# A change to a kernel

A Trainium2 kernel in raw Bass. Each change is traced through the code before it is run; then its result is given, and at the end why.

## The inputs

From the reference program:

~~~python
kernel_name = 'mk_gnn_resnorm_d2_gnn_r32_423d06'
~~~

The reference program's inputs, by name, type and shape:

~~~text
x: float32 [50000, 128]
src: int32 [50000]
dst: int32 [50000]
edge_attr_64: float32 [50000, 64]
L0_gnn_W_edge: float32 [128, 128]
L0_gnn_b_edge: float32 [128]
L0_gnn_W_agg: float32 [256, 128]
L0_gnn_b_agg: float32 [128]
L1_gnn_Wq: float32 [128, 128]
L1_gnn_bq: float32 [128]
L1_gnn_Wk: float32 [128, 128]
L1_gnn_bk: float32 [128]
L1_gnn_Wv: float32 [128, 128]
L1_gnn_bv: float32 [128]
L1_gnn_We: float32 [64, 128]
L1_gnn_Wskip: float32 [128, 128]
L1_gnn_bskip: float32 [128]
L1_gnn_g1: float32 [128]
L1_gnn_b1: float32 [128]
L1_gnn_g2: float32 [128]
L1_gnn_b2: float32 [128]
L1_gnn_Wf1: float32 [128, 512]
L1_gnn_bf1: float32 [512]
L1_gnn_Wf2: float32 [512, 128]
L1_gnn_bf2: float32 [128]
~~~

## The kernel

This version passes the check below. Parts that the changes do not touch are left out, as marked.

~~~python
import concourse.bass as bass
from concourse import mybir
from contextlib import ExitStack
F32 = mybir.dt.float32
BF16 = mybir.dt.bfloat16
I32 = mybir.dt.int32
ALU = mybir.AluOpType
ACT = mybir.ActivationFunctionType
AXX = mybir.AxisListType.X
P = 128
N = 50000
E = 50000
D = 128
ED = 64
H = 8
C = D // H
F = 4 * D
LAYERS = 3
T = 4
GR = T * P
# ... lines 21 to 25 left out
DEEP = 4
# ... lines 27 to 30 left out
PARTS = 3
# ... lines 32 to 39 left out
BIG = 3.0e38
# ... lines 41 to 43 left out
def reached(eng, sem, count, base=0):
    if isinstance(count, int) and count <= 0:
        return
    eng.wait_ge(sem, base + count)
    if eng.engine == mybir.EngineType.SP:
        eng.nop(nofuse=True)
def aligned(eng, start, end):
    return eng.bass.Fori(start, end, engines=[eng.engine], head_slot={eng.engine: 0})
# ... lines 52 to 58 left out
        def do(lag, step):
            if 0 <= n + lag < NG:
                step(n + lag, (n + lag) % ring, (n + lag) // ring)
# ... lines 62 to 73 left out
class Core:
    def __init__(self, nc, ctx):
# ... lines 76 to 81 left out
        self.same_row = dram("same_row", [1, NP + 1], BF16)
# ... lines 83 to 98 left out
        self.ident = ctx.enter_context(nc.sbuf_tensor("ident", [P, P], F32))
        self.earlier = ctx.enter_context(nc.sbuf_tensor("earlier", [P, P], BF16))
# ... lines 101 to 103 left out
        self.bank = [ctx.enter_context(nc.psum_tensor(f"bank{b}", [P, 512], F32)) for b in range(8)]
# ... lines 105 to 126 left out
def make_identity(core):
    nc = core.nc
    done = core.sem("mask_step")
    with nc.Block() as block:
        @block.gpsimd
        def _(pool):
# ... lines 133 to 139 left out
            pool.affine_select(out=core.ident[:, :], in_=core.ident[:, :], compare_op=ALU.not_equal, fill=1.0,
                               base=0, pattern=[[-1, P]], channel_multiplier=1).then_inc(done, 1)
            pool.affine_select(out=core.earlier[:, :], in_=core.earlier[:, :], compare_op=ALU.is_gt, fill=0.0,
                               base=0, pattern=[[1, P]], channel_multiplier=-1).then_inc(done, 1)
            pool.affine_select(out=core.not_earlier[:, :], in_=core.not_earlier[:, :], compare_op=ALU.is_ge, fill=0.0,
                               base=0, pattern=[[-1, P]], channel_multiplier=1).then_inc(done, 1)
def sort_by_window(core, dst, src, x, W_edge, b_edge, W_agg):
    nc, bank = core.nc, core.bank
    with ExitStack() as s:
        def sb(name, shape, dt=F32):
            return s.enter_context(nc.sbuf_tensor(name, shape, dt))
        def two(name, shape, dt=F32):
            return [sb(f"{name}{k}", shape, dt) for k in range(2)]
# ... lines 153 to 155 left out
        same, first0 = sb("so_same", [P, T, P], BF16), sb("so_first0", [1, 1], BF16)
# ... lines 157 to 294 left out
        with nc.Block() as block:
# ... lines 296 to 323 left out
            def _(dve):
# ... lines 325 to 344 left out
                def low_parts(g, k, i):
                    rows, left = (z.rearrange("p (t f) -> p t f", t=T) for z in (bank[6 + k][:, :], rest[:, :]))
# ... lines 347 to 445 left out
def window_tables(core):
    nc = core.nc
    with ExitStack() as s:
        def sb(nm, shape, dt):
            return s.enter_context(nc.sbuf_tensor("wt_" + nm, shape, dt))
# ... lines 451 to 496 left out
def last_edges(core):
    nc, bank = core.nc, core.bank
    with ExitStack() as s:
        def sb(nm, shape, dt=F32):
            return s.enter_context(nc.sbuf_tensor("le_" + nm, shape, dt))
# ... lines 502 to 528 left out
def message_passing(core, W_edge, b_edge, W_agg, b_agg):
    nc, bank = core.nc, core.bank
    agg_bank, edge_bank, msg_bank = ([bank[2 * n + k][:, 0:W] for k in range(2)] for n in range(3))
    with ExitStack() as s:
        def sb(name, shape, dt=F32):
            return s.enter_context(nc.sbuf_tensor(name, shape, dt))
# ... lines 535 to 554 left out
                def do(lag, step):
                    if 0 <= n + lag < NW:
                        step(n + lag, (n + lag) % ring, (n + lag) // ring)
# ... lines 558 to 578 left out
        with nc.Block() as block:
            @block.sync
            def _(sp):
# ... lines 582 to 587 left out
                for layer in range(LAYERS - 1):
# ... lines 589 to 595 left out
                    def store_messages(n):
                        reached(sp, m_ok, wins + n + 1)
                        rows = to[n // 2 * GR:n // 2 * GR + GR, :].rearrange("(p k) f -> p k f", k=T)[:, n % 2 * 2:n % 2 * 2 + 2, :]
# ... lines 599 to 644 left out
            def _(pe):
                pe.wait_ge(wts, 5 * 16)
                for layer in range(LAYERS - 1):
# ... lines 648 to 654 left out
                    def sum_edges(n, r, j):
                        def more(i, at):
                            pe.wait_ge(tile_in, layer * NT + i + 2)
                            pe.wait_ge(more_hot_ok[layer], at + 1)
                            add_tile(r % 2, i + 1, more_hot[:, bass.ds((at & 1) * W, W)]).then_inc(tile_mm[layer], 1)
# ... lines 660 to 686 left out
            def _(act):
                act.wait_ge(wts, 5 * 16)
                for layer in range(LAYERS - 1):
                    wins, turns_done = layer * NW, layer * (NW // RING)
                    def close_block(n, r, j):
                        act.wait_ge(win_mm, wins + n + 1)
                        reached(act, h_st[r % RING], 16 * (turns_done + j * (MSGS // RING) + r // RING))
                        nc.scalar.activation(h_out[r % RING][:, :], agg_bank[r % 2], ACT.Relu, bias=bias_agg[:, 0:1]).then_inc(h_ok, 1)
                    def edge_relu(n, r, j):
                        act.wait_ge(u_mm, wins + n + 1)
                        nc.scalar.activation(msg_c[r % 2][:, :], edge_bank[r % 2], ACT.Relu, bias=bias_edge[:, 0:1]).then_inc(u_ok, 1)
                    def hi_part(n, r, j):
                        act.wait_ge(m_mm, wins + n + 1)
                        reached(act, m_st[r], 16 * (layer * m_uses[r] + j))
                        nc.scalar.activation(msg_out[:, r, :, 0, :], msg_bank[r % 2].rearrange("p (k f) -> p k f", k=2), ACT.Copy).then_inc(hi_ok, 1)
                    def mid_part(n, r, j):
                        act.wait_ge(rest_ok, wins + n + 1)
                        nc.scalar.activation(msg_out[:, r, :, 1, :], rest[r % 2][:, :].rearrange("p (k f) -> p k f", k=2), ACT.Copy).then_inc(mid_ok, 1)
# ... lines 705 to 711 left out
            def _(dve):
                nc.vector.tensor_scalar(first_col[:, :], core.digits[:, 0:NW], float(W), None, ALU.mult).then_inc(tabs_ok, 1)
# ... lines 714 to 716 left out
                for layer in range(LAYERS - 1):
# ... lines 718 to 721 left out
                    def hots(n, r, j):
                        def more(i, at):
                            dve.wait_ge(tile_mm[layer], at + n + 1)
                            hot(more_hot[:, bass.ds((at & 1) * W, W)], n, i + 1).then_inc(more_hot_ok[layer], 1)
# ... lines 726 to 731 left out
                    def rest_part(n, r, j):
                        rows, left = (x.rearrange("p (k f) -> p k f", k=2) for x in (msg_bank[r % 2], rest[r % 2][:, :]))
                        dve.wait_ge(hi_ok, wins + n + 1)
                        reached(dve, m_ok, wins + n - 1)
                        nc.vector.tensor_tensor(left, rows, msg_out[:, r, :, 0, :], ALU.subtract).then_inc(rest_ok, 1)
                    def low_part(n, r, j):
                        left = rest[r % 2][:, :].rearrange("p (k f) -> p k f", k=2)
                        dve.wait_ge(mid_ok, wins + n + 1)
                        nc.vector.tensor_tensor(msg_out[:, r, :, 2, :], left, msg_out[:, r, :, 1, :], ALU.subtract).then_inc(m_ok, 1)
# ... lines 741 to 747 left out
        last = nc.vector.bn_stats(stats[:, t, :], rows[:, t, :])
    last.then_inc(chain, 1)
    dve.wait_ge(chain, at + 1)
    dve.nop(nofuse=True)
    for t in range(T):
        last = nc.vector.bn_aggr(moments[:, t, :], stats[:, t, :])
    return last
def inverse_deviation(nc, pool, chain, at, moments, eps_var, half, out):
    pool.nop(nofuse=True)
    nc.gpsimd.tensor_scalar(eps_var[:, :], moments[:, :, 1], EPS, None, ALU.add).then_inc(chain, 1)
    pool.wait_ge(chain, at + 1)
    return nc.gpsimd.tensor_tensor(out[:, :], eps_var[:, :], half[:, :], ALU.pow)
def bias_parts(core, dve, chain, at, src, rest, hi, mid, parts):
# ... lines 761 to 763 left out
    nc.vector.tensor_tensor(rest, src, hi, ALU.subtract).then_inc(chain, 1)
    nc.vector.tensor_scalar(parts, hi, core.ident[0:PARTS, 0:1], None, ALU.mult).then_inc(chain, 1)
# ... lines 766 to 768 left out
    nc.vector.tensor_tensor(rest, rest, mid, ALU.subtract).then_inc(chain, 1)
    nc.vector.scalar_tensor_tensor(out=parts, in0=mid, scalar=core.ident[0:PARTS, 1:2], in1=parts, op0=ALU.mult, op1=ALU.add).then_inc(chain, 1)
    dve.wait_ge(chain, at + 6)
    nc.vector.scalar_tensor_tensor(out=parts, in0=rest, scalar=core.ident[0:PARTS, 2:3], in1=parts, op0=ALU.mult, op1=ALU.add).then_inc(chain, 1)
    return at + 7
def last_layer(core, W_agg, b_agg, x, w, b):
    nc, bank, ident = core.nc, core.bank, core.ident
    NPJ, HOTS, TURN, BY_ACT = 4 * D, 8, 8, 2
    Q = TURN // 2
    rows_bank, x1_bank, proj_bank = bank[2:4], bank[0], [bank[1], bank[4], bank[5], bank[7]]
    count_bank = bank[6][0:NG, :]
    with ExitStack() as s:
        def sb(name, shape, dt=F32):
            return s.enter_context(nc.sbuf_tensor("ll_" + name, shape, dt))
# ... lines 783 to 785 left out
        weights, bias, proj_parts = sb("weights", [D, NPJ]), sb("bias", [P, NPJ]), sb("proj_parts", [PARTS, NPJ], BF16)
# ... lines 787 to 797 left out
        root, inv, square, rstd, shift = (many(Q, n, [P, T]) for n in ("root", "inv", "square", "rstd", "shift"))
# ... lines 799 to 810 left out
        def rows(t, g):
# ... lines 812 to 814 left out
                def do(lag, step):
                    if 0 <= n + lag < NW:
                        step(n + lag, (n + lag) % TURN, (n + lag) // TURN)
# ... lines 818 to 845 left out
        def _(sp):
            sp.dma_start(w_agg_h[:, :], W_agg[D:2 * D, :]).then_inc(wts, 16)
            for t in range(T):
                sp.dma_start(agg_bias[:, t, :], b_agg.partition_broadcast(PARTS)).then_inc(wts, 16)
            for n, name in enumerate(("Wk", "Wv", "Wq", "Wskip")):
                sp.dma_start(weights[:, n * D:(n + 1) * D], w[name]).then_inc(wts, 16)
            for n, name in enumerate(("bk", "bv", "bq", "bskip")):
                sp.dma_start(bias[:, n * D:(n + 1) * D], b[name].partition_broadcast(P)).then_inc(wts, 16)
            sp.dma_start(b2[:, :], b["b2"].partition_broadcast(P)).then_inc(wts, 16)
            def load_h(n):
                sp.dma_start(h_in[n % RING][:, :], core.h_cols[:, n * W:(n + 1) * W]).then_inc(h_ld[n % RING], 16)
            def load_x(g):
                if g == NG - 1:
                    sp.dma_start(x_in[g % Q][0:LAST, :, :], x[g * GR:N, :].rearrange("(p k) f -> p k f", k=T)).then_inc(x_ld[g % Q], 16)
                else:
                    sp.dma_start(x_in[g % Q][:, :, :], rows(x, g)).then_inc(x_ld[g % Q], 16)
            def store(g):
                k = g % 2
                reached(sp, xb2_ok, g + 1)
                sp.dma_start(rows(core.x1_rows, g), x1_b2[k][:, :, :]).then_inc(st_x1[k], 16)
                reached(sp, by_act, BY_ACT * (g + 1))
                reached(sp, by_dve, (T - BY_ACT) * (g + 1))
                sp.dma_start(rows(core.kv_rows, g), proj[k][:, :, 0:2 * D]).then_inc(st[k], 16)
                sp.dma_start(rows(core.q_rows, g), proj[k][:, :, 2 * D:3 * D]).then_inc(st[k], 16)
                sp.dma_start(rows(core.skip_rows, g), proj[k][:, :, 3 * D:4 * D]).then_inc(st[k], 16)
# ... lines 871 to 886 left out
        def _(pool):
# ... lines 888 to 890 left out
            for c in range(NT // CHUNK):
# ... lines 892 to 898 left out
                for i in range(c * CHUNK, (c + 1) * CHUNK):
                    r, q = i % TILES, c % (TILES // CHUNK)
                    pool.indirect_dma_start(gathered[:, r * PARTS * D:(r + 1) * PARTS * D], None, core.msg_rows[(LAYERS - 1) % 2],
                                            bass.IndirectOffsetOnAxis(ap=core.other_idx[:, i:i + 1], axis=0)).then_inc(g_in[q], 16)
# ... lines 903 to 907 left out
        def _(pe):
# ... lines 909 to 912 left out
            def add_tile(r, i, hot):
                at = (i & (TILES - 1)) * (PARTS * D)
                for half in range(2):
                    to = rows_bank[r // 2 % 2][:, (r % 2 * 2 + half) * P:(r % 2 * 2 + half + 1) * P]
                    for d in range(PARTS):
                        product = nc.tensor.matmul(to, hot(half), gathered[:, bass.ds(at + d * D, D)], start=False, stop=True, skip_group_check=True)
                return product
            def sum_edges(n, r, j):
                def more(i, at):
                    pe.wait_ge(tile_in, i + 2)
                    pe.wait_ge(more_hot_ok, at + 1)
                    add_tile(r, i + 1, lambda half: more_hot[:, bass.ds((at & 1) * W + half * P, P)]).then_inc(tile_mm, 1)
# ... lines 925 to 946 left out
            def turn_x1(g, q, j):
                pe.wait_ge(x1_ok, g + 1)
                reached(pe, cols_ok, g)
                for t in range(T):
                    last = nc.tensor.transpose(x1_bank[:, t * P:(t + 1) * P], x1[q][:, t, :], ident[:, :])
# ... lines 952 to 969 left out
        def _(act):
            act.wait_ge(zero_ok, 2)
            def roots(g, q, j):
                act.wait_ge(mom_ok, g + 1)
                reached(act, rstd_ok, g - Q + 1)
                nc.scalar.activation(root[q][:, :], moments[q][:, :, 1], ACT.Sqrt, bias=eps_col[:, 0:1], scale=0.25).then_inc(root_ok, 1)
            def normalize(g, q, j):
# ... lines 977 to 979 left out
                for t in range(T):
                    last = nc.scalar.activation(x1[q][:, t, :], y[q][:, t, :], ACT.Identity, bias=shift[q][:, t:t + 1], scale=rstd[q][:, t:t + 1])
                last.then_inc(x1_ok, 1)
            def x1_columns(g, q, j):
                act.wait_ge(x1_t, g + 1)
                reached(act, mm, T * (g - 1))
                nc.scalar.activation(x1_cols[q % 2][:, :], x1_bank[:, :], ACT.Copy).then_inc(cols_ok, 1)
            def evict(g, q, j):
                reached(act, st[q % 2], 48 * (2 * j + q // 2))
                for t in range(T - BY_ACT, T):
                    act.wait_ge(mm, T * g + t + 1)
                    nc.scalar.activation(proj[q % 2][:, t, :], proj_bank[t][:, :], ACT.Copy).then_inc(by_act, 1)
# ... lines 992 to 998 left out
        def _(dve):
            nc.vector.memset(zero_cols[:, :], 0.0).then_inc(zero_ok, 1)
            nc.vector.memset(eps_col[:, :], 0.25 * EPS).then_inc(zero_ok, 1)
            nc.vector.tensor_scalar(first_col[:, :], core.digits[:, 0:NW], float(W), None, ALU.mult).then_inc(tabs_ok, 1)
            dve.sem_inc(tile_mm, 1)
            dve.wait_ge(wts, 14 * 16)
            nc.vector.tensor_tensor(weights[:, 3 * D:4 * D], weights[:, 3 * D:4 * D], ident[:, :], ALU.add).then_inc(parts_c, 1)
            at = bias_parts(core, dve, parts_c, 1, agg_bias[:, :, :].rearrange("a t f -> a (t f)"), part_rest[:, :], part_hi[:, :], part_mid[:, :], agg_parts[:, :])
            dve.wait_ge(parts_c, at)
            bias_parts(core, dve, parts_c, at, bias[0:PARTS, :], part_rest[:, :], part_hi[:, :], part_mid[:, :], proj_parts[:, :])
            dve.wait_ge(tabs_ok, 1)
            def hot(to, n, i):
                return nc.vector.tensor_scalar(to, core.digits[:, :], first_col[:, bass.ds(n, 1)], core.column[:, bass.ds(i, 1)],
                                               ALU.add, ALU.is_equal)
            def hots(n, r, j):
                def more(i, at):
                    dve.wait_ge(tile_mm, at + n + 1)
                    hot(more_hot[:, bass.ds((at & 1) * W, W)], n, i + 1).then_inc(more_hot_ok, 1)
# ... lines 1017 to 1022 left out
            def target_hots(n, r, j):
                reached(dve, dst_mm, n - RING + 1)
                for t in range(2):
                    nc.vector.tensor_scalar(lo_hot[r % RING][:, t, :], core.digits[:, :], core.dst_lo[:, bass.ds(2 * n + t, 1)], None, ALU.is_equal)
                    made = nc.vector.tensor_scalar(hi_hot[r % RING][:, t, :], core.digits[:, 0:NW], core.dst_hi[:, bass.ds(2 * n + t, 1)], None, ALU.is_equal)
                made.then_inc(dst_hot_ok, 1)
            def add_rows(g, q, j):
# ... lines 1030 to 1033 left out
                nc.vector.scalar_tensor_tensor(out=y[q][:, :, :], in0=rows_bank[q % 2][:, :].rearrange("p (t f) -> p t f", t=T), scalar=0.0,
                                               in1=x_in[q][:, :, :], op0=ALU.max, op1=ALU.add).then_inc(y_ok, 1)
                dve.wait_ge(y_ok, g + 1)
                norm_stats(nc, dve, stat_c, g, y[q], stats[q], moments[q]).then_inc(mom_ok, 1)
            def deviations(g, q, j):
                dve.wait_ge(root_ok, g + 1)
                nc.vector.reciprocal(inv[q][:, :], root[q][:, :]).then_inc(rstd_c, 1)
                dve.wait_ge(rstd_c, 4 * g + 1)
                nc.vector.scalar_tensor_tensor(out=square[q][:, :], in0=moments[q][:, :, 1], scalar=EPS, in1=inv[q][:, :],
                                               op0=ALU.add, op1=ALU.mult).then_inc(rstd_c, 1)
                dve.wait_ge(rstd_c, 4 * g + 2)
                nc.vector.scalar_tensor_tensor(out=inv[q][:, :], in0=square[q][:, :], scalar=0.25, in1=root[q][:, :],
                                               op0=ALU.mult, op1=ALU.add).then_inc(rstd_c, 1)
                dve.wait_ge(rstd_c, 4 * g + 3)
                nc.vector.reciprocal(rstd[q][:, :], inv[q][:, :]).then_inc(rstd_c, 1)
                dve.wait_ge(rstd_c, 4 * g + 4)
                nc.vector.scalar_tensor_tensor(out=shift[q][:, :], in0=moments[q][:, :, 0], scalar=-1.0, in1=rstd[q][:, :],
                                               op0=ALU.mult, op1=ALU.mult).then_inc(rstd_ok, 1)
            def add_b2(g, q, j):
                dve.wait_ge(x1_ok, g + 1)
                reached(dve, st_x1[q % 2], 16 * (2 * j + q // 2))
                nc.vector.tensor_tensor(x1_b2[q % 2][:, :, :], x1[q][:, :, :], b2[:, :].unsqueeze(1).broadcast_to([P, T, D]), ALU.add).then_inc(xb2_ok, 1)
            def add_biases(g, q, j):
                reached(dve, st[q % 2], 48 * (2 * j + q // 2))
                for t in range(T - BY_ACT):
                    dve.wait_ge(mm, T * g + t + 1)
                    nc.vector.tensor_tensor(proj[q % 2][:, t, :], proj_bank[t][:, :], bias[:, :], ALU.add).then_inc(by_dve, 1)
            def turn(do):
                do(-3, group(add_rows))
                do(-6, group(deviations))
                do(-8, group(add_b2))
                do(-10, group(add_biases))
                do(0, hots)
                do(0, target_hots)
            blocks(dve, turn)
            dve.wait_ge(dst_mm, NW)
            nc.vector.tensor_copy(core.dst_count[0:NG, :], count_bank).then_inc(tabs_ok, 1)
def attention(core, edge_attr, We):
    nc, bank, ident = core.nc, core.bank, core.ident
    with ExitStack() as s:
        def sb(name, shape, dt=F32):
            return s.enter_context(nc.sbuf_tensor(name, shape, dt))
        def two(name, shape, dt=F32):
# ... lines 1077 to 1102 stand in the diff
                "weight_transposed", "decay_product", "decay_rows_ready", "weighted_ready", "weighted_transposed", "den_ready",
                "num_ready", "sums_transposed", "den_guarded", "inverse_ready", "rows_ready"))
        block = s.enter_context(nc.Block())
# ... lines 1106 to 1112 stand in the diff
                if isinstance(g, int) and g == NG - 1:
                    whole, rest = (E - g * GR) // P, (E - g * GR) % P
                    sp.dma_start(attr[k][0:rest, whole, :], edge_attr[g * GR + whole * P:E, :]).then_inc(rest_in, 16)
                    sp.wait_ge(rest_in, 16)
                    sp.dma_start(attr[k][:, 0:whole, :], edge_attr[g * GR:g * GR + whole * P, :].rearrange("(t p) f -> p t f", p=P)).then_inc(a_in[k], 16)
# ... lines 1118 to 1125 stand in the diff
                sp.dma_start(core.at_rows[bass.ds(g * GR, GR), :].rearrange("(t p) f -> p t f", p=P), rows[k][:, :, :]).then_inc(st[k], 16)
            def turn(do):
                do(4, load)
                do(4, load_flags)
                do(-3, store)
            turns(sp, turn, DEEP)
            sp.wait_ge(zero_st, 16)
            for k in range(DEEP):
# ... lines 1134 to 1146 stand in the diff
                for t in range(T):
                    at = g * T + t
                    pool.indirect_dma_start(kv[g % DEEP][:, t, :], None, core.kv_rows,
                                            bass.IndirectOffsetOnAxis(ap=core.kv_idx[:, at:at + 1], axis=0)).then_inc(g_in[g % DEEP], 16)
                    pool.indirect_dma_start(q[g % DEEP][:, t, :], None, core.q_rows,
                                            bass.IndirectOffsetOnAxis(ap=core.node_idx[:, at:at + 1], axis=0)).then_inc(g_in[g % DEEP], 16)
            for g in range(NG):
                gather(g)
# ... lines 1155 to 1171 stand in the diff
                pe.wait_ge(num_ok, g + 1)
                pe.wait_ge(den_ok, g + 1)
                reached(pe, rows_ok, g)
# ... lines 1175 to 1181 stand in the diff
                reached(pe, num_ok, g)
                for t in range(T):
                    last = nc.tensor.transpose(wv_bank[:, t * P:(t + 1) * P], wv[:, t, :], ident[:, :])
# ... lines 1185 to 1194 stand in the diff
                pe.nop(nofuse=True)
                for t in range(T):
# ... lines 1197 to 1203 stand in the diff
                last.then_inc(e_mm, 1)
            def turn(do):
                do(-2, turn_weight)
                do(-2, expand_decay)
                do(-2, turn_weighted)
# ... lines 1209 to 1214 stand in the diff
            def decay_copy(g, k, i):
# ... lines 1216 to 1240 stand in the diff
            turns(act, turn, DEEP)
        @block.vector
# ... lines 1243 to 1264 stand in the diff
                dve.wait_ge(wv_t, g + 1)
                dve.wait_ge(decd_ok, g + 1)
                reached(dve, back_t, g - 1)
                reached(dve, num_ok, g)
                nc.vector.tensor_tensor_scan(num[k][:, :], decay_d[:, :], wv_bank[:, :],
# ... lines 1270 to 1320 stand in the diff
            turns(dve, turn, DEEP)
def feed_forward(core, w, out):
    nc, bank, ident = core.nc, core.bank, core.ident
    FC = F // P
    with ExitStack() as s:
        def sb(name, shape, dt=F32):
            return s.enter_context(nc.sbuf_tensor(name, shape, dt))
        def two(name, shape, dt=F32):
            return [sb(f"{name}{k}", shape, dt) for k in range(2)]
        w1, w2 = sb("ff_w1", [D, F]), sb("ff_w2", [P, FC, D])
        g1, b1, bf1, bf2 = sb("ff_g1", [D, 1]), sb("ff_b1", [D, 1]), sb("ff_bf1", [P, FC]), sb("ff_bf2", [D, 1])
        g2 = sb("ff_g2", [P, D])
        agg, skip, x1_b2 = two("ff_agg", [P, T, D]), two("ff_skip", [P, T, D]), two("ff_x1", [P, T, D])
        y, xh, h_c = two("ff_y", [P, T, D]), two("ff_xhat", [P, T, D]), two("ff_h_cols", [D, GR])
        act_c = [sb(f"ff_gelu{c}", [P, GR]) for c in range(FC)]
        hid_bank, out_bank, z_bank = (bank[1], bank[2], bank[5], bank[1]), bank[3:5], bank[6:8]
        z_c, dev = two("ff_z_cols", [D, GR]), two("ff_deviation", [P, T, D])
        v, fin = two("ff_v", [P, T, D]), two("ff_out", [P, T, D])
        stats = [two(f"ff_stats{n}_", [P, T, 6]) for n in range(3)]
        mom = [two(f"ff_moments{n}_", [P, T, 2]) for n in range(3)]
        epv = [two(f"ff_eps_var{n}_", [P, T]) for n in range(3)]
        rstd = [two(f"ff_rstd{n}_", [P, T]) for n in range(3)]
        half, shift = sb("ff_half", [P, T]), [two(f"ff_shift{n}_", [P, T]) for n in range(3)]
# ... lines 1344 to 1352 left out
        def _(sp):
            with nc.allow_non_contiguous_dma(reason="bias values, one per partition"):
# ... lines 1355 to 1359 left out
                sp.dma_start(g2[:, :], w["g2"].partition_broadcast(P)).then_inc(wts, 16)
            def rows(t, g):
                return t[bass.ds(g * GR, GR), :].rearrange("(p k) f -> p k f", k=T)
            def load_skip(g, k, i):
                reached(sp, y_ok, g - 1)
                sp.dma_start(skip[k][:, :, :], rows(core.skip_rows, g)).then_inc(skip_in[k], 16)
            def load_x1(g, k, i):
                reached(sp, v_ok, g - 1)
                sp.dma_start(x1_b2[k][:, :, :], rows(core.x1_rows, g)).then_inc(x1_in[k], 16)
            def store(g, k, i):
# ... lines 1370 to 1372 left out
                else:
                    sp.dma_start(rows(out, g), fin[k][:, :, :]).then_inc(st[k], 16)
# ... lines 1375 to 1382 left out
        def _(pool):
# ... lines 1384 to 1386 left out
            def gather(g, tiles):
# ... lines 1388 to 1390 left out
                for t in tiles:
                    at = g * T + t
                    pool.indirect_dma_start(agg[g % 2][:, t, :], None, core.at_rows,
                                            bass.IndirectOffsetOnAxis(ap=core.last_idx[:, at:at + 1], axis=0)).then_inc(agg_in[g % 2], 16)
# ... lines 1395 to 1408 left out
        def _(dve):
            dve.wait_ge(wts, 7 * 16)
            def mean_shift(m, used):
                def step(g, k, i):
# ... lines 1413 to 1415 left out
                    dve.nop(nofuse=True)
                    nc.vector.scalar_tensor_tensor(out=shift[m][k][:, :], in0=mom[m][k][:, :, 0], scalar=-1.0, in1=rstd[m][k][:, :],
                                                   op0=ALU.mult, op1=ALU.mult).then_inc(shift_ok[m], 1)
                return step
            def y_moments(g, k, i):
# ... lines 1421 to 1423 left out
                nc.vector.tensor_tensor(y[k][:, :, :], agg[k][:, :, :], skip[k][:, :, :], ALU.add).then_inc(y_ok, 1)
# ... lines 1425 to 1427 left out
            def residual(g, k, i):
# ... lines 1429 to 1431 left out
                nc.vector.scalar_tensor_tensor(out=z_c[k][:, :], in0=out_bank[k][:, :], scalar=bf2[:, 0:1], in1=h_c[k][:, :],
                                               op0=ALU.add, op1=ALU.add).then_inc(z_ok, 1)
            def z_deviation(g, k, i):
# ... lines 1435 to 1440 left out
                for t in range(T):
                    last = nc.vector.scalar_tensor_tensor(out=dev[k][:, t, :], in0=z_rows[:, t, :], scalar=mom[1][k][:, t, 0:1],
                                                          in1=g2[:, :], op0=ALU.subtract, op1=ALU.mult)
                last.then_inc(dev_ok, 1)
            def v_sum(g, k, i):
# ... lines 1446 to 1449 left out
                for t in range(T):
                    last = nc.vector.scalar_tensor_tensor(out=v[k][:, t, :], in0=dev[k][:, t, :], scalar=rstd[1][k][:, t:t + 1],
                                                          in1=x1_b2[k][:, t, :], op0=ALU.mult, op1=ALU.add)
# ... lines 1453 to 1465 left out
        def _(pe):
            pe.wait_ge(wts, 7 * 16)
            def turn_y(g, k, i):
                pe.wait_ge(xh_ok, g + 1)
                reached(pe, h_ok, g)
                for t in range(T):
                    last = nc.tensor.transpose(bank[0][:, t * P:(t + 1) * P], xh[k][:, t, :], ident[:, :])
                last.then_inc(xh_t, 1)
            def turn_z(g, k, i):
                pe.wait_ge(z_ok, g + 1)
                reached(pe, dev_ok, g - 1)
                for t in range(T):
                    last = nc.tensor.transpose(z_bank[k][:, t * P:(t + 1) * P], z_c[k][:, t * P:(t + 1) * P], ident[:, :])
# ... lines 1479 to 1508 left out
        def _(act):
            act.wait_ge(wts, 7 * 16)
            def h_cols(g, k, i):
                act.wait_ge(xh_t, g + 1)
                reached(act, z_ok, g - 1)
                nc.scalar.activation(h_c[k][:, :], bank[0][:, :], ACT.Identity, bias=b1[:, 0:1], scale=g1[:, 0:1]).then_inc(h_ok, 1)
            def gelu(c):
                def step(g, k, i):
# ... lines 1517 to 1519 left out
                    nc.scalar.activation(act_c[c][:, :], hid_bank[c][:, :], ACT.Gelu, bias=bf1[:, c:c + 1]).then_inc(ge, 1)
                return step
            def normalize(m, src, dst, ready, g, k):
                act.wait_ge(shift_ok[m], g + 1)
                for t in range(T):
                    last = nc.scalar.activation(dst[:, t, :], src[:, t, :], ACT.Identity, bias=shift[m][k][:, t:t + 1],
                                                scale=rstd[m][k][:, t:t + 1])
# ... lines 1527 to 1544 left out
        core = Core(nc, ctx)
# ... lines 1546 to 1574 left out
~~~

## The check

Each version is built for the chip and then run in the instruction-level simulator with its race detector on. The run must end, and the outputs must be finite and agree with the reference within bounds. A version can fail by a data race, a semaphore race, a deadlock, NaN or inf, wrong values, a read of memory that it has not written, or a refusal by the build. The simulator fills memory that was never written with NaN and refuses most reads of bytes that still belong to an earlier tile. The race detector takes semaphore waits and drains, with what follows from them, as order. Queue order serves between TensorE's matmuls and transposes, except in the row-tile case below; on another engine it does not order a compute instruction's write after an earlier compute instruction's read, whatever the distance. It also counts as data races, when nothing orders them, two engines on one PSUM bank and 32-partition quadrant, reads included; two matmuls from different row tiles of one tiling mode into one bank and quadrant; and two Pool instructions in which different Q7 cores both read or both write the same 16 partitions, the cores being counted from each operand's start partition. A wait on an engine's compute instruction covers its earlier compute instructions. Most reads of SBUF or PSUM bytes last written under another tensor's name are refused, padding included.

## Change 1, to the kernel above

~~~diff
--- before.py
+++ after.py
@@ -1077,26 +1077,28 @@
             return [sb(f"{name}{k}", shape, dt) for k in range(2)] * (DEEP // 2)
         def deep(name, shape, dt=F32):
             return [sb(f"{name}{k}", shape, dt) for k in range(DEEP)]
-        w_e, expand = sb("at_we", [ED, D]), sb("at_expand", [H, D])
+        w_e, expand, big = sb("at_we", [ED, D]), sb("at_expand", [H, D]), sb("at_big", [2, H], BF16)
         kv, q = deep("at_kv", [P, T, 2 * D]), deep("at_q", [P, T, D])
         attr, attr_cols = deep("at_attr", [P, T, ED]), sb("at_attr_cols", [ED, GR])
-        k_e, v_e, prod = sb("at_k_e", [P, T, D]), two("at_v_e", [P, T, D]), sb("at_prod", [P, T, D])
+        v_e, prod = deep("at_v_e", [P, T, D]), sb("at_prod", [P, T, D])
         logits = two("at_logits", [P, T, H])
-        logit_c, brk = two("at_logit_cols", [H, GR]), two("at_break", [H, GR])
-        same = deep("at_same", [H, GR], BF16)
+        same = deep("at_same", [2, GR], BF16)
         top = two("at_top", [H, 1 + GR])
-        drop, decay, weight = sb("at_drop", [H, GR]), two("at_decay", [H, GR]), two("at_weight", [H, GR])
+        decay, weight = two("at_decay", [H, GR]), two("at_weight", [H, GR])
         decay_d, wv = sb("at_decay_rows", [D, GR]), sb("at_weighted", [P, T, D])
         num, den = two("at_num", [D, GR]), two("at_den", [H, GR])
         inv, rows, zero_row = sb("at_inv", [P, T * H]), deep("at_rows", [P, T, D]), sb("at_zero_row", [1, D])
-        attr_bank, e_bank, logit_bank, weight_bank, decay_bank, wv_bank, num_bank, den_bank = bank
+        attr_bank, e_bank, logit_bank, side_bank, decay_bank, wv_bank, num_bank, break_bank = bank
+        weight_rows, den_rows = side_bank[:, 0:T * H], side_bank[:, 2 * T * H:3 * T * H]
+        logit_cols, break_cols, logit_c = logit_bank[0:H, :], break_bank[0:H, :], two("at_logit_cols", [H, GR])
+        FILLED = 2 * DEEP + 3
         wts, setup, rest_in = core.sem("at_weights_in"), core.sem("at_setup"), core.sem("at_rest_in")
         g_in, a_in, same_in, st = ([core.sem(f"at_{n}{k}") for k in range(DEEP)] for n in ("gathered", "attr_in", "flags_in", "stored"))
         zero_st = core.sem("at_zero_row_stored")
-        (a_t, a_ok, e_mm, ve_ok, ke_ok, prod_ok, log_ok, log_t, logc_ok, brk_ok, top_ok, drop_ok, diff_ok, w_ok, dec_ok) = (
+        (a_t, a_ok, e_mm, ve_ok, ke_ok, prod_ok, log_ok, log_t, logc_ok, brk_mm, top_ok, drop_ok, diff_ok, w_ok, dec_ok) = (
             core.sem("at_" + n) for n in (
                 "attr_transposed", "attr_cols_ready", "e_product", "v_e_ready", "k_e_ready", "prod_ready", "logits_ready",
-                "logits_transposed", "logit_cols_ready", "break_ready", "top_ready", "drop_ready", "differences_ready",
+                "logits_transposed", "logit_cols_ready", "break_product", "top_ready", "drop_ready", "differences_ready",
                 "weight_ready", "decay_ready"))
         w_t, dec_mm, decd_ok, wv_ok, wv_t, den_ok, num_ok, back_t, cap_ok, inv_ok, rows_ok = (
             core.sem("at_" + n) for n in (
@@ -1106,7 +1108,7 @@
         @block.sync
         def _(sp):
             sp.dma_start(w_e[:, :], We).then_inc(wts, 16)
-            sp.wait_ge(setup, DEEP + 2)
+            sp.wait_ge(setup, FILLED)
             sp.dma_start(core.at_rows[NP:NP + 1, :], zero_row[:, :]).then_inc(zero_st, 16)
             def load(g, k, i):
                 reached(sp, a_t, g - DEEP + 1)
@@ -1118,8 +1120,8 @@
                 else:
                     sp.dma_start(attr[k][:, :, :], edge_attr[bass.ds(g * GR, GR), :].rearrange("(t p) f -> p t f", p=P)).then_inc(a_in[k], 16)
             def load_flags(g, k, i):
-                reached(sp, brk_ok, g - DEEP + 1)
-                sp.dma_start(same[k][:, :], core.same_row[0, bass.ds(g * GR, GR)].partition_broadcast(H)).then_inc(same_in[k], 16)
+                reached(sp, brk_mm, g - DEEP + 1)
+                sp.dma_start(same[k][0:1, :], core.same_row[0:1, bass.ds(g * GR, GR)]).then_inc(same_in[k], 16)
             def store(g, k, i):
                 sp.wait_ge(rows_ok, g + 1)
                 sp.nop(nofuse=True)
@@ -1134,13 +1136,13 @@
                 sp.wait_ge(st[k], 16 * ((NG - k + DEEP - 1) // DEEP))
         @block.gpsimd
         def _(pool):
-            pool.memset(expand[:, :], 1.0).then_inc(setup, 1)
-            pool.wait_ge(setup, DEEP + 2)
-            pool.affine_select(out=expand[:, :], in_=expand[:, :], compare_op=ALU.is_ge, fill=0.0,
-                               base=0, pattern=[[1, D]], channel_multiplier=-C).then_inc(setup, 1)
-            pool.wait_ge(setup, DEEP + 3)
-            pool.affine_select(out=expand[:, :], in_=expand[:, :], compare_op=ALU.is_ge, fill=0.0,
-                               base=C - 1, pattern=[[-1, D]], channel_multiplier=C).then_inc(setup, 1)
+            pool.memset(expand[:, :], 0.0).then_inc(setup, 1)
+            pool.memset(big[:, :], BIG).then_inc(setup, 1)
+            pool.wait_ge(setup, FILLED)
+            pool.affine_select(out=expand[:, :].rearrange("p (c h) -> p c h", h=H), in_=expand[:, :].rearrange("p (c h) -> p c h", h=H),
+                               compare_op=ALU.not_equal, fill=1.0, base=0, pattern=[[0, C], [1, H]], channel_multiplier=-1).then_inc(setup, 1)
+            pool.affine_select(out=big[:, :], in_=big[:, :], compare_op=ALU.is_ge, fill=-BIG,
+                               base=0, pattern=[[0, H]], channel_multiplier=-1).then_inc(setup, 1)
             def gather(g):
                 reached(pool, prod_ok, g - DEEP + 1)
                 reached(pool, ve_ok, g - DEEP + 1)
@@ -1155,17 +1157,19 @@
         @block.tensor
         def _(pe):
             pe.wait_ge(wts, 16)
-            pe.wait_ge(setup, DEEP + 4)
+            pe.wait_ge(setup, FILLED + 2)
             def turn_weight(g, k, i):
                 pe.wait_ge(w_ok, g + 1)
                 reached(pe, wv_ok, g)
+                reached(pe, cap_ok, g - 1)
                 pe.nop(nofuse=True)
                 for t in range(T):
-                    last = nc.tensor.transpose(weight_bank[:, t * H:(t + 1) * H], weight[k][:, t * P:(t + 1) * P], ident[0:H, 0:H])
+                    last = nc.tensor.transpose(weight_rows[:, t * H:(t + 1) * H], weight[k][:, t * P:(t + 1) * P], ident[0:H, 0:H])
                 last.then_inc(w_t, 1)
             def expand_decay(g, k, i):
                 pe.wait_ge(dec_ok, g + 1)
                 reached(pe, decd_ok, g)
+                reached(pe, den_ok, g)
                 pe.nop(nofuse=True)
                 nc.tensor.matmul(decay_bank[:, :], expand[:, :], decay[k][:, :], start=True, stop=True).then_inc(dec_mm, 1)
             def turn_back(g, k, i):
@@ -1175,7 +1179,7 @@
                 for t in range(T):
                     nc.tensor.transpose(num_bank[:, t * P:(t + 1) * P], num[k][:, t * P:(t + 1) * P], ident[:, :])
                 for t in range(T):
-                    last = nc.tensor.transpose(den_bank[:, t * H:(t + 1) * H], den[k][:, t * P:(t + 1) * P], ident[0:H, 0:H])
+                    last = nc.tensor.transpose(den_rows[:, t * H:(t + 1) * H], den[k][:, t * P:(t + 1) * P], ident[0:H, 0:H])
                 last.then_inc(back_t, 1)
             def turn_weighted(g, k, i):
                 pe.wait_ge(wv_ok, g + 1)
@@ -1185,10 +1189,15 @@
                 last.then_inc(wv_t, 1)
             def turn_logits(g, k, i):
                 pe.wait_ge(log_ok, g + 1)
-                reached(pe, logc_ok, g)
+                reached(pe, diff_ok, 2 * g)
                 for t in range(T):
-                    last = nc.tensor.transpose(logit_bank[0:H, t * P:(t + 1) * P], logits[k][:, t, :], ident[:, :])
+                    last = nc.tensor.transpose(logit_cols[:, t * P:(t + 1) * P], logits[k][:, t, :], ident[:, :])
                 last.then_inc(log_t, 1)
+            def break_product(g, k, i):
+                pe.wait_ge(same_in[k], 16 * (i + 1))
+                reached(pe, diff_ok, 2 * g)
+                pe.nop(nofuse=True)
+                nc.tensor.matmul(break_cols, big[:, :], same[k][:, :], start=True, stop=True).then_inc(brk_mm, 1)
             def edge_features(g, k, i):
                 pe.wait_ge(a_in[k], 16 * (i + 1))
                 reached(pe, a_ok, g)
@@ -1197,7 +1206,7 @@
                     last = nc.tensor.transpose(attr_bank[0:ED, t * P:(t + 1) * P], attr[k][:, t, :], ident[:, :])
                 last.then_inc(a_t, 1)
                 pe.wait_ge(a_ok, g + 1)
-                reached(pe, ve_ok, g)
+                reached(pe, prod_ok, g)
                 for t in range(T):
                     last = nc.tensor.matmul(e_bank[:, t * P:(t + 1) * P], attr_cols[:, t * P:(t + 1) * P], w_e[:, :],
                                             start=True, stop=True)
@@ -1209,6 +1218,7 @@
                 do(-3, turn_back)
                 do(1, edge_features)
                 do(0, turn_logits)
+                do(0, break_product)
             turns(pe, turn, DEEP)
         @block.scalar
         def _(act):
@@ -1216,25 +1226,20 @@
                 act.wait_ge(dec_mm, g + 1)
                 reached(act, num_ok, g)
                 nc.scalar.activation(decay_d[:, :], decay_bank[:, :], ACT.Copy).then_inc(decd_ok, 1)
-            def breaks(g, k, i):
-                act.wait_ge(same_in[k], 16 * (i + 1))
-                reached(act, drop_ok, g - 1)
-                nc.scalar.activation(brk[k][:, :], same[k][:, :], ACT.Copy, scale=BIG, bias=-BIG).then_inc(brk_ok, 1)
             def logit_copy(g, k, i):
                 act.wait_ge(log_t, g + 1)
-                reached(act, diff_ok, 2 * (g - 1))
-                nc.scalar.activation(logit_c[k][:, :], logit_bank[0:H, :], ACT.Copy, scale=float(C) ** -0.5).then_inc(logc_ok, 1)
+                reached(act, top_ok, 2 * (g - 1))
+                nc.scalar.activation(logit_c[k][:, :], logit_cols, ACT.Copy).then_inc(logc_ok, 1)
             def attr_copy(g, k, i):
                 act.wait_ge(a_t, g + 1)
                 reached(act, e_mm, g)
                 nc.scalar.activation(attr_cols[:, :], attr_bank[0:ED, :], ACT.Copy).then_inc(a_ok, 1)
             def exponentials(g, k, i):
                 act.wait_ge(diff_ok, 2 * g + 2)
-                nc.scalar.activation(weight[k][:, :], weight[k][:, :], ACT.Exp).then_inc(w_ok, 1)
-                nc.scalar.activation(decay[k][:, :], decay[k][:, :], ACT.Exp).then_inc(dec_ok, 1)
+                nc.scalar.activation(weight[k][:, :], weight[k][:, :], ACT.Exp, scale=float(C) ** -0.5).then_inc(w_ok, 1)
+                nc.scalar.activation(decay[k][:, :], decay[k][:, :], ACT.Exp, scale=float(C) ** -0.5).then_inc(dec_ok, 1)
             def turn(do):
                 do(-2, decay_copy)
-                do(0, breaks)
                 do(1, attr_copy)
                 do(-1, exponentials)
                 do(0, logit_copy)
@@ -1243,22 +1248,23 @@
         def _(dve):
             for k in range(DEEP):
                 nc.vector.memset(attr[k][:, :, :], 0.0).then_inc(setup, 1)
+                nc.vector.memset(same[k][:, :], 1.0).then_inc(setup, 1)
             nc.vector.memset(zero_row[:, :], 0.0).then_inc(setup, 1)
             nc.vector.memset(top[0][:, 0:1], 0.0).then_inc(top_ok, 1)
             def weigh(g, k, i):
                 dve.wait_ge(w_t, g + 1)
                 dve.wait_ge(ve_ok, g + 1)
                 reached(dve, wv_t, g)
-                nc.vector.tensor_tensor(wv[:, :, :].rearrange("p t (h c) -> p (t h) c", h=H),
-                                        v_e[k][:, :, :].rearrange("p t (h c) -> p (t h) c", h=H),
-                                        weight_bank[:, 0:T * H].unsqueeze(2).broadcast_to([P, T * H, C]), ALU.mult).then_inc(wv_ok, 1)
+                nc.vector.tensor_tensor(wv[:, :, :].rearrange("p t (c h) -> p t h c", h=H),
+                                        v_e[k][:, :, :].rearrange("p t (h c) -> p t h c", h=H),
+                                        weight_rows.rearrange("p (t h) -> p t h", h=H).unsqueeze(3).broadcast_to([P, T, H, C]), ALU.mult).then_inc(wv_ok, 1)
             def den_scan(g, k, i):
                 first = isinstance(g, int) and g == 0
                 dve.wait_ge(w_ok, g + 1)
-                dve.wait_ge(dec_ok, g + 1)
+                dve.wait_ge(decd_ok, g + 1)
                 reached(dve, back_t, g - 1)
                 reached(dve, den_ok, g)
-                nc.vector.tensor_tensor_scan(den[k][:, :], decay[k][:, :], weight[k][:, :],
+                nc.vector.tensor_tensor_scan(den[k][:, :], decay_bank[0:H, :], weight[k][:, :],
                                              0.0 if first else den[(k + 1) % DEEP][:, GR - 1:GR], ALU.mult, ALU.add).then_inc(den_ok, 1)
             def num_scan(g, k, i):
                 first = isinstance(g, int) and g == 0
@@ -1270,51 +1276,49 @@
                                              0.0 if first else num[(k + 1) % DEEP][:, GR - 1:GR], ALU.mult, ALU.add).then_inc(num_ok, 1)
             def part(k, a):
                 return kv[k][:, :, a * D:(a + 1) * D], e_bank[:, :].rearrange("p (t f) -> p t f", t=T)
-            def edge_values(g, k, i):
-                dve.wait_ge(ke_ok, g + 1)
-                reached(dve, wv_ok, g - 1)
-                nc.vector.tensor_tensor(v_e[k][:, :, :], *part(k, 1), ALU.add).then_inc(ve_ok, 1)
             def edge_logits(g, k, i):
                 dve.wait_ge(g_in[k], 128 * (i + 1))
                 dve.wait_ge(e_mm, g + 1)
-                reached(dve, prod_ok, g)
-                nc.vector.tensor_tensor(k_e[:, :, :], *part(k, 0), ALU.add).then_inc(ke_ok, 1)
+                reached(dve, wv_ok, g - DEEP + 1)
+                nc.vector.tensor_tensor(v_e[k][:, :, :], *part(k, 1), ALU.add).then_inc(ve_ok, 1)
+                dve.wait_ge(ve_ok, g + 1)
+                key, e_rows = part(k, 0)
+                nc.vector.tensor_tensor(e_rows, key, e_rows, ALU.add).then_inc(ke_ok, 1)
                 dve.wait_ge(ke_ok, g + 1)
                 reached(dve, log_ok, g)
-                nc.vector.tensor_tensor(prod[:, :, :], q[k][:, :, :], k_e[:, :, :], ALU.mult).then_inc(prod_ok, 1)
+                nc.vector.tensor_tensor(prod[:, :, :], q[k][:, :, :], e_rows, ALU.mult).then_inc(prod_ok, 1)
                 dve.wait_ge(prod_ok, g + 1)
                 reached(dve, log_t, g - 1)
                 nc.vector.tensor_reduce(logits[k][:, :, :].rearrange("p t h -> p (t h)"),
                                         prod[:, :, :].rearrange("p t (h c) -> p (t h) c", h=H), AXX, ALU.add).then_inc(log_ok, 1)
             def maxima(g, k, i):
                 dve.wait_ge(logc_ok, g + 1)
-                dve.wait_ge(brk_ok, g + 1)
+                dve.wait_ge(brk_mm, g + 1)
                 dve.wait_ge(top_ok, 2 * g + 1)
-                nc.vector.tensor_tensor_scan(top[k][:, 1:1 + GR], brk[k][:, :], logit_c[k][:, :], top[k][:, 0:1],
+                nc.vector.tensor_tensor_scan(top[k][:, 1:1 + GR], break_cols, logit_c[k][:, :], top[k][:, 0:1],
                                              ALU.add, ALU.max).then_inc(top_ok, 1)
                 dve.wait_ge(top_ok, 2 * g + 2)
-                nc.vector.tensor_tensor(drop[:, :], top[k][:, 0:GR], brk[k][:, :], ALU.add).then_inc(drop_ok, 1)
+                nc.vector.tensor_tensor(break_cols, top[k][:, 0:GR], break_cols, ALU.add).then_inc(drop_ok, 1)
                 reached(dve, w_t, g - 1)
-                nc.vector.tensor_tensor(weight[k][:, :], logit_c[k][:, :], top[k][:, 1:1 + GR], ALU.subtract).then_inc(diff_ok, 1)
+                nc.vector.tensor_tensor(weight[k][:, :], logit_cols, top[k][:, 1:1 + GR], ALU.subtract).then_inc(diff_ok, 1)
                 nc.vector.tensor_copy(top[(k + 1) % DEEP][:, 0:1], top[k][:, GR:GR + 1]).then_inc(top_ok, 1)
                 dve.wait_ge(drop_ok, g + 1)
                 reached(dve, dec_mm, g - 1)
-                nc.vector.tensor_tensor(decay[k][:, :], drop[:, :], top[k][:, 1:1 + GR], ALU.subtract).then_inc(diff_ok, 1)
+                nc.vector.tensor_tensor(decay[k][:, :], break_cols, top[k][:, 1:1 + GR], ALU.subtract).then_inc(diff_ok, 1)
             def divide(g, k, i):
                 dve.wait_ge(back_t, g + 1)
-                nc.vector.tensor_scalar(inv[:, :], den_bank[:, 0:T * H], 1e-30, None, ALU.max).then_inc(cap_ok, 1)
+                nc.vector.tensor_scalar(inv[:, :], den_rows, 1e-30, None, ALU.max).then_inc(cap_ok, 1)
                 dve.wait_ge(cap_ok, g + 1)
                 nc.vector.reciprocal(inv[:, :], inv[:, :]).then_inc(inv_ok, 1)
                 dve.wait_ge(inv_ok, g + 1)
                 reached(dve, st[k], 16 * i)
-                nc.vector.tensor_tensor(rows[k][:, :, :].rearrange("p t (h c) -> p (t h) c", h=H),
-                                        num_bank[:, :].rearrange("p (n c) -> p n c", c=C),
-                                        inv[:, :].unsqueeze(2).broadcast_to([P, T * H, C]), ALU.mult).then_inc(rows_ok, 1)
+                nc.vector.tensor_tensor(rows[k][:, :, :].rearrange("p t (h c) -> p t h c", h=H),
+                                        num_bank[:, :].rearrange("p (t c h) -> p t h c", t=T, h=H),
+                                        inv[:, :].rearrange("p (t h) -> p t h", h=H).unsqueeze(3).broadcast_to([P, T, H, C]), ALU.mult).then_inc(rows_ok, 1)
             def turn(do):
                 do(0, edge_logits)
                 do(-2, weigh)
                 do(-2, den_scan)
-                do(0, edge_values)
                 do(-2, num_scan)
                 do(-3, divide)
                 do(-1, maxima)
~~~

### Trace

1. Hunks in order.
 - Allocation: `k_e`, `brk`, `drop` go; `v_e` becomes four slots; `same` becomes [2, GR]; `big` [2, H] bf16 is new; bank[3] is `side_bank` (weight columns 0:32, den columns 64:96); bank[7] is `break_bank`; `FILLED` = 11; `brk_ok` becomes `brk_mm`.
 - Sync: setup wait 11; flags go to row 0 only, behind `brk_mm`.
 - Pool: `expand` is rebuilt head-minor; `big` is filled.
 - PE: `turn_weight` gains `cap_ok`, `expand_decay` gains `den_ok`, `turn_back` writes `den_rows`, `turn_logits` waits `diff_ok`, `break_product` is new, `edge_features` waits `prod_ok`.
 - ACT: `breaks` is removed, `logit_copy` waits `top_ok`, the scale moves into Exp.
 - DVE: memsets of `same`; new layouts in `weigh` and `divide`; `den_scan` reads `decay_bank`; keys and drop run in place in PSUM; `edge_values` is merged.

2. Setup count. DVE adds 4 + 4 + 1 = 9 and Pool adds 2, so 11 = `2 * DEEP + 3`. Both affine selects follow the wait at 11 and bring 13, which PE awaits as `FILLED + 2`. The flag DMAs come after SP's wait at 11, so memset precedes DMA on row 0. All Pool operands start at partition 0, so the Q7 split agrees. The counts agree.

3. Contents of `big`. The select value is -p with `is_ge`: row 0 keeps BIG, row 1 gets -BIG. Row 1 of `same` stays 1.0, since the DMA writes only `[0:1, :]`. The product is BIG*flag - BIG: 0 or about -3e38. BIG rounds to bf16 identically in both rows and lies below bf16's maximum of about 3.39e38, so the flag 1 cancels exactly. K=2, M=8, N=512 fills exactly one 2 KiB bank, with fp32 output.

4. Contents of `expand`. The value is h' - p, `not_equal` keeps 0.0 and the diagonal becomes 1.0. Column c*8+h is 1 for partition h. Row d of `decay_bank` is head d % 8, so rows 0:8 are heads 0 to 7 in order, as `den_scan` needs against `weight`. `wv` is written "(c h)", its transpose has row c*8+h, and `num` multiplies it by the matching decay. `num_bank` is read "(t c h)" and `rows` written "(h c)". Does `inv` match? Its columns are t*8+h, from `den_rows[:, t * H:(t + 1) * H]`. It matches. Each operand has three free dimensions (T, H, C); the Trainium skill's scalar-operand page describes tensor_tensor as taking three 3-D patterns. These fit if the partition is counted apart, as the start-address plus step/count encoding suggests.

5. Could `side_bank` collide? At turn n, PE runs `turn_weight(n-2)`, `expand_decay`, `turn_weighted(n-2)`, `turn_back(n-3)`. For n=10, `turn_weight(8)` waits `cap_ok` >= 7, that is `divide(6)`'s read of `den_rows`; the last `turn_back` issued was 6. It also waits `wv_ok` >= 8, so `weigh(7)` is over. Does `turn_back(7)` meet `weigh(8)`'s read? `turn_weighted(8)` ahead of it waits `wv_ok` >= 9, so that read is finished. In the last turn there is no newer weigh. `start` clears bits, not data, so unread rows survive; nothing accumulates there.

6. `decay_bank`. `den_scan(g)` waits `decd_ok` g+1, so both the matmul and ACT's read are done. `expand_decay(g+1)` waits `decd_ok` g+1 and `den_ok` g+1. ACT's next copy needs that matmul. ACT and DVE never overlap in the bank. The scan has one PSUM input and `weight` in SBUF.

7. `e_bank`. `edge_logits(g)` waits `e_mm` g+1, reads values, waits `ve_ok` g+1, writes key+e in place, waits `ke_ok` g+1, then multiplies with `q`. Each instruction has one PSUM input, and the write is fp32. `edge_features(g+1)` waits `prod_ok` g+1, after all three. For g=0 the count 0 returns at once with the bank unused. The removed `edge_values` took waits `ke_ok` and `wv_ok` g-1 away. With four slots, `wv_ok` g-3 means `weigh(g-4)` is done, exactly the former user of the slot.

8. `logit_bank`. `turn_logits(g)` waits `diff_ok` 2g, both differences of g-1. The weight difference reading `logit_cols` follows `logc_ok` g+1, so ACT has left the bank. `logit_copy(g)` overwrites the slot of g-2, now read only by scan g-2. Counting `top_ok`: 1 from the memset and 2 per group, so scan g-2 brings 2(g-2)+2 = 2(g-1), the awaited value.

9. `break_bank`. The scan waits `brk_mm` g+1; the in-place drop waits `top_ok` 2g+2, so the scan's read is over; the decay difference waits `drop_ok` g+1; the next product waits `diff_ok` 2g+2. `same[k]` is reloaded at `brk_mm` g-3, after product g-4. One DMA per slot semaphore is in flight, because product g-4 itself awaited `same_in`.

10. Older DVE reads. Scan g writes `top[k]`, read last by the decay difference of g-2. The `drop_ok` g wait inside maxima g-1 covers a later DVE instruction, hence that read. `decay[k]` loses its den reader; `dec_mm` g-1 covers PE's read. `weight[k]` has `w_t`, and `den_scan(g-2)` lies a turn back with completed waits such as `ve_ok` g+2 between. The column-0 copy into the other `top` follows drop g-1, already awaited.

11. Can the tighter waits form a cycle? Take turn n. PE's `turn_logits(n)` needs maxima(n-1), the end of DVE turn n. That turn needs `e_mm` n+1 and `logc_ok` n (turn n-1), plus `w_t`, `dec_mm`, `wv_t` and `back_t`, all issued by PE earlier in turn n. ACT's `decay_copy(n-2)` stands first in its turn. `edge_features(n+1)` needs `prod_ok` n+1, from DVE's first step, and `a_ok` from ACT, whose copy awaits only `a_t` and `e_mm` n+1. `cap_ok` n-3 and `den_ok` n-2 come from DVE turn n-1. First turns (n = 0, 1, 2) drop the negative-lag steps and zero counts. The final `turn_back(97)` needs only `den_scan` and `num_scan` of 97. No cycle appears.

12. Numerics. Maxima are taken on unscaled logits, and 0.25 moves into Exp for both `weight` and `decay`; the ratios equal the old ones. The subtraction uses PSUM values against a max of exact fp32 copies, so it is at most 0. A break gives Exp of about -7.5e37, which is 0. The drop sum stays near -3e38, finite for ordinary logits.

13. Space. Adding two `v_e` slots costs 4 KiB, and removing `k_e`, two `brk` and `drop` frees 8 KiB. The footprint falls. The body of `turns` is left out; its printed use with these same lags is all that is relied on.

14. No fault was found. The riskiest new access is two transposed results sharing `side_bank`; `reached(pe, cap_ok, g - 1)` together with `turn_weighted`'s `wv_ok` wait closes it. What remains is a small risk in builder acceptance of the three-free-dimension broadcasts. The forecast is that the version passes.

Verdict before the run: it passes the check (chance of passing: 87 in 100).

### Result

The version passed the check. It also gave the right result on a Trainium2 chip.

## Why change 1 passed

A near version failed with a data race:

~~~text
PsumBankConflict: PSUM bank conflict (core 0): DVE READ(bank4) and the earlier Activation READ(bank4) both use PSUM bank 4, partitions 0-31, and nothing orders them: the earlier instruction is Activation instruction #2752 and engine DVE is only synchronized with Activation instructions through #2750.
Prior Instruction I-40214 : ACT Activation wait:S[at_decay_product]>=1 out=[dt.float32@at_decay_rows_set:[[512, 128], [1, 512]]] in=[dt.float32@bank4_set:[[512, 128], [1, 512]], 0, 1, 0] func=ActivationFunctionType.Copy  update:S[at_decay_rows_ready]++1
[cut]
~~~

From that version to this one:

~~~diff
--- before.py
+++ after.py
@@ -1162,4 +1162,5 @@
                 pe.wait_ge(w_ok, g + 1)
                 reached(pe, wv_ok, g)
+                reached(pe, cap_ok, g - 1)
                 pe.nop(nofuse=True)
                 for t in range(T):
@@ -1261,5 +1262,5 @@
                 first = isinstance(g, int) and g == 0
                 dve.wait_ge(w_ok, g + 1)
-                dve.wait_ge(dec_mm, g + 1)
+                dve.wait_ge(decd_ok, g + 1)
                 reached(dve, back_t, g - 1)
                 reached(dve, den_ok, g)
~~~

The easiest place to break is `decay_bank`, bank 4. It now has two readers on different engines: ACT's `decay_copy` and DVE's `den_scan`, which reads `decay_bank[0:H, :]` in place of `decay`. The Trainium skill's PSUM page says that two engines on one bank and 32-partition quadrant collide, reads against reads included, and the check counts it too.

`dve.wait_ge(decd_ok, g + 1)` keeps them apart, because `decd_ok` rises only when ACT's copy has completed. On the other side, `expand_decay` waits `decd_ok` and `den_ok` up to g before it refills the bank.

The near version waited `dec_mm`, which the matmul raises. ACT's copy and DVE's scan were then both released by the same product. Its message shows that pair: the earlier ACT instruction waits `S[at_decay_product]>=1`, reads bank4 and updates `at_decay_rows_ready`, and a DVE read of bank4 is unordered with it in partitions 0-31. The DVE instruction is not printed; it is likely `den_scan` of group 0, whose eight rows lie in that quadrant. What the near version does on a chip is not run.

The trace in hindsight. The forecast was right. Step 6 decided it: `den_scan` waits `decd_ok` g+1, so ACT's read is over, and the refill waits for both readers. Step 5 closes `side_bank` in the same way.

Step 11 is false where it says "First turns (n = 0, 1, 2) drop the negative-lag steps". At n=1 `maxima` of group 0 runs at lag -1, and at n=2 `turn_weight`, `weigh` and `den_scan` of group 0 run at lag -2; only lag -3 is still absent there. It is also false where it says that the final `turn_back(97)` needs only `den_scan` and `num_scan` of 97: the printed `reached(pe, rows_ok, g)` makes it wait for `divide(96)` too, which DVE issues a turn earlier. The absence of a cycle stands.

Step 13 says that the body of `turns` is left out and that it relies only on its printed use. The result settles step 14's doubt: the builder accepts the broadcasts with three free dimensions.

To carry over. When a DVE operand moves from an SBUF copy to the PSUM bank from which ACT also reads, check that one reader waits for the other's completion; a wait on the matmul that filled the bank releases both at once.
